# A change to a kernel

A Trainium2 kernel in Tile. Each change is traced through the code before it is run; then its result is given, and at the end why.

## The kernel

This version passes the check below.

~~~python
from contextlib import ExitStack
import concourse.bass as bass
import concourse.tile as tile
from concourse import mybir
from concourse._compat import with_exitstack
from concourse.masks import make_identity
F32 = mybir.dt.float32
I32 = mybir.dt.int32
AF = mybir.ActivationFunctionType
ALU = mybir.AluOpType
AX = mybir.AxisListType
P = 128
SLOT_ENGINES = [mybir.EngineType.SP, mybir.EngineType.PE, mybir.EngineType.DVE]
SYNC = mybir.DependencyQuery.ANY_SYNC
AFTER = mybir.DependencyInfo(mybir.DependencyClass.Sync, mybir.DependencyReason.DATA)
def rows_to_all(ap: bass.AP, n: int) -> bass.AP:
    return bass.AP(tensor=ap.tensor, offset=ap.offset, ap=[[0, P], [1, n]])
@with_exitstack
def kernel_body(
    ctx: ExitStack,
    tc: tile.TileContext,
    x: bass.AP,
    adj: bass.AP,
    w0: bass.AP,
    a0: bass.AP,
    wf: bass.AP,
    bf: bass.AP,
    w1g: bass.AP,
    a1g: bass.AP,
    router: bass.AP,
    w1: bass.AP,
    b1: bass.AP,
    w2: bass.AP,
    b2: bass.AP,
    out: bass.AP,
):
    nc = tc.nc
    B, N, D = x.shape
    E = router.shape[0]
    H = 4
    HD = D // H
    KT = D // P
    NT = N // P
    EPS = 1e-5
    SLOPE0, SLOPE1 = 0.2, 0.01
    CHUNKS = (4,) * 15 + (2, 1)
    ROUTED = sum(CHUNKS)
    assert ROUTED == B - 1
    NTC = max(CHUNKS) * NT
    PAIR = 2 * P
    CAP = ROUTED * NT * P // PAIR + 1
    ROW = D + 4
    TICKS = 3
    const = ctx.enter_context(tc.tile_pool(name="const", bufs=1))
    io = ctx.enter_context(tc.tile_pool(name="io", bufs=2))
    work = ctx.enter_context(tc.tile_pool(name="work", bufs=2))
    small = ctx.enter_context(tc.tile_pool(name="small", bufs=4))
    keep = ctx.enter_context(tc.tile_pool(name="keep", bufs=1))
    psum = ctx.enter_context(tc.tile_pool(name="psum", bufs=2, space=bass.MemoryType.PSUM))
    def bank(name, shape):
        t = psum.tile([P, 2 * D], F32, tag="bank", name=name, bufs=8)
        n = 1
        for s in shape:
            n *= s
        t = t[:, :n]
        if len(shape) == 2:
            t = t.rearrange("p (a b) -> p a b", a=shape[0])
        elif len(shape) == 3:
            t = t.rearrange("p (a b c) -> p a b c", a=shape[0], b=shape[1])
        return t
    x_rows = x.rearrange("b n d -> (b n) d")
    out_rows = out.rearrange("b n d -> (b n) d")
    def load_batch(b):
        t = io.tile([P, NT, D], F32, tag="xin", name=f"xin_{b}", bufs=6)
        nc.sync.dma_start(
            out=t, in_=x_rows[b * N : (b + 1) * N, :].rearrange("(t p) d -> p t d", p=P)
        )
        return t
    AHEAD = 3
    xin = {0: load_batch(0)}
    ident = const.tile([P, P], F32, tag="ident", name="ident")
    make_identity(nc, ident)
    ones = const.tile([P, P], F32, tag="ones", name="ones")
    nc.vector.memset(ones, 1.0)
    mean_w = const.tile([P, P], F32, tag="mean_w", name="mean_w")
    nc.vector.memset(mean_w, 1.0 / D)
    mhalf = const.tile([P, NT], F32, tag="mhalf", name="mhalf")
    nc.vector.memset(mhalf, -0.5)
    adj_i = work.tile([P, NT, N], adj.dtype, tag="z", name="adj_i", bufs=6)
    nc.scalar.dma_start(out=adj_i, in_=adj.rearrange("(t p) j -> p t j", p=P))
    masks = []
    for layer, op in enumerate((ALU.is_gt, ALU.not_equal)):
        mf = work.tile([P, NT, N], F32, tag="xT", name=f"maskf{layer}", bufs=4)
        nc.vector.tensor_scalar(mf, adj_i, 0.0, None, op0=op)
        pm = bank("pm", [NT, N])
        for t in range(NT):
            for j in range(NT):
                nc.tensor.transpose(
                    pm[:, j, t * P : (t + 1) * P], mf[:, t, j * P : (j + 1) * P], ident
                )
        m = const.tile([P, NT, N], F32, tag=f"mask{layer}", name=f"mask{layer}")
        nc.vector.tensor_copy(m, pm)
        masks.append(m)
    def center(w, cols):
        pc = bank("pc", [cols])
        for k in range(KT):
            nc.tensor.matmul(pc, mean_w, w[:, k, :], start=(k == 0), stop=(k == KT - 1))
        for k in range(KT):
            nc.vector.tensor_sub(w[:, k, :], w[:, k, :], pc)
    def gnn_weights(w, a, heads, slope, name):
        d = D // heads
        wx = const.tile([P, KT, heads, d + 3], F32, tag=name, name=name)
        for k in range(KT):
            nc.sync.dma_start(
                out=wx[:, k, :, :d],
                in_=w[k * P : (k + 1) * P, :].rearrange("p (h d) -> p h d", h=heads),
            )
        av = work.tile([P, 2, d], F32, tag="e", name=name + "_a")
        nc.scalar.dma_start(out=av.rearrange("p s d -> p (s d)"), in_=rows_to_all(a, 2 * d))
        prod = work.tile([P, heads, d], F32, tag="hp", name=name + "_p")
        for k in range(KT):
            for s, c in ((0, d + 1), (1, d)):
                nc.vector.tensor_mul(
                    prod, wx[:, k, :, :d], av[:, s : s + 1, :].to_broadcast([P, heads, d])
                )
                nc.vector.tensor_reduce(wx[:, k, :, c : c + 1], prod, AX.X, ALU.add)
            nc.vector.tensor_scalar(
                wx[:, k, :, d + 1 : d + 2], wx[:, k, :, d + 1 : d + 2], 1.0 - slope, None,
                op0=ALU.mult,
            )
            nc.vector.tensor_scalar(
                wx[:, k, :, d + 2 : d + 3], wx[:, k, :, d : d + 1], slope - 1.0, None,
                op0=ALU.mult,
            )
        flat = wx.rearrange("p k h c -> p k (h c)")
        center(flat, heads * (d + 3))
        return flat
    wx0 = gnn_weights(w0, a0, H, SLOPE0, "wx0")
    wx1 = gnn_weights(w1g, a1g, 1, SLOPE1, "wx1")
    wf_in = work.tile([P, KT, D], F32, tag="xT", name="wf_in", bufs=4)
    xin.update({b: load_batch(b) for b in range(1, AHEAD)})
    nc.scalar.dma_start(out=wf_in, in_=wf.rearrange("(t p) i -> p t i", p=P))
    wfT = const.tile([P, KT, D], F32, tag="wfT", name="wfT")
    pw = bank("pw", [KT, D])
    for t in range(KT):
        for k in range(KT):
            nc.tensor.transpose(
                pw[:, k, t * P : (t + 1) * P], wf_in[:, t, k * P : (k + 1) * P], ident
            )
    nc.vector.tensor_copy(wfT, pw)
    center(wfT, D)
    bias_f = const.tile([P, D], F32, tag="bias_f", name="bias_f")
    nc.scalar.dma_start(out=bias_f, in_=rows_to_all(bf, D))
    nc.vector.tensor_scalar(bias_f, bias_f, -1.0, None, op0=ALU.add)
    r_in = work.tile([E, D], F32, tag="x1b", name="r_in")
    nc.scalar.dma_start(out=r_in, in_=router)
    rT = const.tile([P, KT, E], F32, tag="rT", name="rT")
    pr = bank("pr", [KT, E])
    for k in range(KT):
        nc.tensor.transpose(pr[:, k, :], r_in[:, k * P : (k + 1) * P], ident[:E, :E])
    nc.vector.tensor_copy(rT, pr)
    C_B1, WROW = KT * D, KT * D + 64
    WBUFS, XBUFS = 7, 6
    wpack = tc.dram_tile([E, P, WROW], F32, name="wpack")
    w2s = const.tile([P, E, KT * D], F32, tag="w2s", name="w2s")
    b2s = const.tile([P, E, D], F32, tag="b2s", name="b2s")
    def fetch_w1(e):
        wt = io.tile([P, WROW], F32, tag="we", name=f"wt_{e}", bufs=WBUFS)
        nc.vector.memset(wt[:, C_B1:], 0.0)
        nc.sync.dma_start(
            out=wt[:, :C_B1].rearrange("p (k f) -> p k f", k=KT),
            in_=w1[e].rearrange("(k p) f -> p k f", p=P),
        )
        nc.sync.dma_start(
            out=wt[:, C_B1 : C_B1 + KT], in_=b1[e].rearrange("(t p) -> p t", p=P)
        )
        return wt
    def pack_expert(e):
        wt = fetch_w1(e)
        nc.sync.dma_start(
            out=w2s[:, e, :].rearrange("p (k f) -> p k f", k=KT),
            in_=w2[e].rearrange("(k p) f -> p k f", p=P),
        )
        nc.sync.dma_start(out=b2s[:, e, :], in_=rows_to_all(b2[e], D))
        yield 90
        nc.sync.dma_start(out=wpack[e], in_=wt)
    xs_d = tc.dram_tile([(E * CAP + 1) * PAIR, ROW], F32, name="xs")
    fill = const.tile([P, 2, ROW], F32, tag="fill", name="fill")
    nc.gpsimd.memset(fill, 0.0)
    nc.gpsimd.iota(
        fill[:, :, D : D + 1], pattern=[[1, 2], [1, 1]], base=ROUTED * N, channel_multiplier=2,
        allow_small_or_imprecise_dtypes=True,
    )
    nc.vector.memset(fill[:, :, D + 1 : D + 2], -1.0)
    based = []
    def fill_spare():
        nc.sync.dma_start(
            out=xs_d[E * CAP * PAIR :, :].rearrange("(p t) c -> p t c", t=2), in_=fill
        )
        d = nc.sync.dma_start(
            out=out_rows[ROUTED * N :, :].rearrange("(p t) c -> p t c", t=2), in_=fill[:, :, :D]
        )
        tc.add_to_no_dep_group("out", d.ins)
        based.append(d.ins)
        yield 90
    setup = [lambda e=e: pack_expert(e) for e in range(E)] + [fill_spare]
    tri = const.tile([P, P], F32, tag="tri", name="tri")
    nc.gpsimd.memset(tri, 1.0)
    nc.gpsimd.affine_select(
        out=tri, in_=tri, pattern=[[1, P]], base=0, channel_multiplier=-1,
        compare_op=ALU.is_gt, fill=0.0,
    )
    def iota(shape, pattern, base, by_partition, name):
        t = const.tile([P] + shape, F32, tag=name, name=name)
        nc.gpsimd.iota(
            t, pattern=pattern, base=base, channel_multiplier=by_partition,
            allow_small_or_imprecise_dtypes=True,
        )
        return t
    JOBS = 2 * E
    em8 = iota([E], [[1, E]], -E, 0, "em8")
    jrow = iota([JOBS], [[1, JOBS]], 0, 0, "jrow")
    token = iota([NTC], [[P, NTC]], 0, 1, "token")
    region = iota([E], [[CAP, E]], 0, 0, "region")
    scan_mask = const.tile([P, E, NTC], F32, tag="scan_mask", name="scan_mask")
    nc.vector.memset(scan_mask, 1.0)
    nc.vector.memset(scan_mask[:, :, 0:1], 0.0)
    def norm_stats(src):
        stats = small.tile([P, NT, 6], F32, tag="stats", name="stats")
        mv = small.tile([P, NT, 2], F32, tag="mv", name="mv", bufs=6)
        for t in range(NT):
            nc.vector.bn_stats(stats[:, t, :], src[:, t, :])
            nc.vector.bn_aggr(mv[:, t, :], stats[:, t, :])
        rstd = small.tile([P, NT], F32, tag="rstd", name="rstd", bufs=8)
        nc.gpsimd.tensor_scalar_add(rstd, mv[:, :, 1], EPS)
        nc.gpsimd.tensor_tensor(rstd, rstd, mhalf, ALU.pow)
        return mv, rstd
    def transposed(src):
        pt = bank("pt", [KT, N])
        for t in range(NT):
            for k in range(KT):
                nc.tensor.transpose(
                    pt[:, k, t * P : (t + 1) * P], src[:, t, k * P : (k + 1) * P], ident
                )
        dst = work.tile([P, KT, N], F32, tag="xT", name="xT", bufs=4)
        nc.scalar.copy(dst, pt)
        return dst
    def projected(xT, wx, heads, rstd):
        d = D // heads
        pqs = []
        for t in range(NT):
            pq = bank("pq", [heads, d + 3])
            for k in range(KT):
                nc.tensor.matmul(
                    pq.rearrange("p h c -> p (h c)"), xT[:, k, t * P : (t + 1) * P], wx[:, k, :],
                    start=(k == 0), stop=(k == KT - 1),
                )
            pqs.append(pq)
        q = work.tile([P, NT, heads, d + 3], F32, tag=f"q{heads}", name="q",
                       bufs=3 if heads > 1 else 2)
        for t, pq in enumerate(pqs):
            nc.scalar.activation(
                q[:, t, :, d:], pq[:, :, d:], AF.Exp, scale=rstd[:, t : t + 1]
            )
        for t, pq in enumerate(pqs):
            nc.vector.scalar_tensor_tensor(
                q[:, t, :, :d], pq[:, :, :d], rstd[:, t : t + 1],
                q[:, t, :, d : d + 1].to_broadcast([P, heads, d]), op0=ALU.mult, op1=ALU.mult,
            )
        return q
    def scores(q, heads, hs, mask, probs):
        d = D // heads
        pd = bank("pd", [len(hs), N])
        for i, h in enumerate(hs):
            for t in range(NT):
                nc.tensor.transpose(
                    pd[:, i, t * P : (t + 1) * P],
                    q[:, t, h, d + 1 : d + 2].to_broadcast([P, P]), ident,
                )
        for i, h in enumerate(hs):
            z = work.tile([P, NT, N], F32, tag="z", name="z", bufs=6)
            for j in range(NT):
                nc.vector.scalar_tensor_tensor(
                    z[:, j, :], pd[:, i, :], q[:, j, h, d + 2 : d + 3], mask[:, j, :],
                    op0=ALU.max, op1=ALU.mult,
                )
            probs.append(z)
    def attended(q, heads, probs):
        d = D // heads
        pvs = []
        for t in range(NT):
            pv = bank("pv", [heads, d + 1])
            for h, z in enumerate(probs):
                for j in range(NT):
                    nc.tensor.matmul(
                        pv[:, h, :], z[:, j, t * P : (t + 1) * P], q[:, j, h, : d + 1],
                        start=(j == 0), stop=(j == NT - 1),
                    )
            pvs.append(pv)
        rinv = small.tile([P, NT, heads], F32, tag=f"rinv{heads}", name="rinv")
        for t, pv in enumerate(pvs):
            nc.vector.reciprocal(rinv[:, t, :, None], pv[:, :, d : d + 1])
        return pvs, rinv
    def batch_layers(b, c0, xng, lg):
        x0 = xin.pop(b)
        if b + AHEAD < B:
            xin[b + AHEAD] = load_batch(b + AHEAD)
        _, rstd = norm_stats(x0)
        xT = transposed(x0)
        yield 20
        q = projected(xT, wx0, H, rstd)
        yield 10
        probs = []
        scores(q, H, range(0, 2), masks[0], probs)
        yield 10
        scores(q, H, range(2, 4), masks[0], probs)
        yield 50
        pvs, rinv = attended(q, H, probs)
        hp = work.tile([P, NT, D], F32, tag="hp", name="hp")
        for t, pv in enumerate(pvs):
            nc.vector.tensor_tensor(
                hp[:, t, :].rearrange("p (h d) -> p h d", h=H), pv[:, :, :HD],
                rinv[:, t, :, None].to_broadcast([P, H, HD]), ALU.mult,
            )
        yield 20
        ex = work.tile([P, NT, D], F32, tag="e", name="e")
        nc.scalar.activation(ex, hp, AF.Exp)
        x1 = work.tile([P, NT, D], F32, tag="x1", name="x1", bufs=2)
        nc.vector.scalar_tensor_tensor(x1, hp, 0.0, x0, op0=ALU.max, op1=ALU.add)
        nc.vector.scalar_tensor_tensor(x1, ex, 1.0, x1, op0=ALU.min, op1=ALU.add)
        yield 30
        x1b = work.tile([P, NT, D], F32, tag="x1b", name="x1b")
        nc.gpsimd.tensor_add(x1b, x1, bias_f[:, None, :].to_broadcast([P, NT, D]))
        _, rstd = norm_stats(x1)
        xT = transposed(x1)
        yield 70
        pf = bank("pf", [NT, D])
        for t in range(NT):
            for k in range(KT):
                nc.tensor.matmul(
                    pf[:, t, :], xT[:, k, t * P : (t + 1) * P], wfT[:, k, :],
                    start=(k == 0), stop=(k == KT - 1),
                )
        x2 = work.tile([P, NT, D], F32, tag="x2", name="x2", bufs=4)
        for t in range(NT):
            nc.vector.scalar_tensor_tensor(
                x2[:, t, :], pf[:, t, :], rstd[:, t : t + 1], x1b[:, t, :],
                op0=ALU.mult, op1=ALU.add,
            )
        _, rstd = norm_stats(x2)
        yield 60
        xT = transposed(x2)
        yield 20
        q = projected(xT, wx1, 1, rstd)
        yield 10
        probs = []
        scores(q, 1, range(1), masks[1], probs)
        yield 40
        pvs, rinv = attended(q, 1, probs)
        yield 5
        rel = work.tile([P, NT, D], F32, tag="rel", name="rel")
        for t, pv in enumerate(pvs):
            nc.scalar.activation(
                rel[:, t, :], pv[:, 0, :D], AF.Relu, scale=rinv[:, t, :]
            )
        nc.gpsimd.tensor_add(x2, x2, rel)
        yield 60
        mv, rstd = norm_stats(x2)
        yield 15
        by = small.tile([P, 2, NT], F32, tag="by", name="by")
        nc.vector.scalar_tensor_tensor(
            by[:, 0], mv[:, :, 0], -1.0, rstd, op0=ALU.mult, op1=ALU.mult
        )
        nc.vector.tensor_scalar(by[:, 1], rstd, 1.0, None, op0=ALU.add)
        yield 50
        xe = keep.tile([P, NT, ROW], F32, tag="xng", name="xng", bufs=XNG)
        base = work.tile([P, NT, D], F32, tag="base", name="base")
        for t in range(NT):
            nc.scalar.activation(
                xe[:, t, :D], x2[:, t, :], AF.Identity, bias=by[:, 0, t : t + 1],
                scale=rstd[:, t : t + 1],
            )
        for t in range(NT):
            nc.scalar.activation(
                base[:, t, :], x2[:, t, :], AF.Identity, bias=by[:, 0, t : t + 1],
                scale=by[:, 1, t : t + 1],
            )
        xng.append(xe)
        yield 35
        if b < ROUTED:
            d = nc.sync.dma_start(
                out=out_rows[b * N : (b + 1) * N, :].rearrange("(t p) d -> p t d", p=P), in_=base
            )
            tc.declare_no_dep(
                d.ins, query=SYNC, group="out", reason="no row is added to before its chunk has been sent"
            )
            tc.add_to_no_dep_group("out", d.ins)
            based.append(d.ins)
            nc.sync.nop()
        xT = transposed(xe[:, :, :D])
        yield 50
        pl = bank("pl", [NT, E])
        for t in range(NT):
            for k in range(KT):
                nc.tensor.matmul(
                    pl[:, t, :], xT[:, k, t * P : (t + 1) * P], rT[:, k, :],
                    start=(k == 0), stop=(k == KT - 1),
                )
        nc.vector.tensor_copy(lg[:, c0 : c0 + NT, :], pl)
        if b == ROUTED:
            last_batch.update(base=base, xT=xT)
    XNG = 8
    last_batch = {}
    def whole(out, in_):
        big = 1.5 * 2.0**23
        nc.vector.tensor_scalar(out, in_, big, None, op0=ALU.add)
        nc.vector.tensor_scalar(out, out, -big, None, op0=ALU.add)
    def chunk_tile(shape, name, c, bufs=1, dt=F32):
        return keep.tile([P] + shape, dt, tag=name, name=f"{name}_{c}", bufs=bufs)
    def top_two(c, nt, lg):
        rt = lambda shape, name: chunk_tile(shape, name, c)
        vec, tt = nc.vector, nc.vector.tensor_tensor
        emb = em8[:, None, :].to_broadcast([P, nt, E])
        ohs, tops, first, lcur = [], [], None, lg
        for k in range(2):
            top = rt([nt], f"top{k}")
            vec.tensor_reduce(top, lcur, AX.X, ALU.max)
            eq = rt([nt, E], "eq")
            tt(eq, lcur, top[:, :, None].to_broadcast([P, nt, E]), ALU.is_equal)
            tt(eq, eq, emb, ALU.mult)
            least = rt([nt], f"least{k}")
            vec.tensor_reduce(least, eq, AX.X, ALU.min)
            oh = rt([nt, E], f"oh{k}")
            tt(oh, emb, least[:, :, None].to_broadcast([P, nt, E]), ALU.is_equal)
            if k == 0:
                first = least
                l2 = rt([nt, E], "l2")
                vec.scalar_tensor_tensor(l2, oh, -3.0e38, lg, op0=ALU.mult, op1=ALU.add)
                lcur = l2
            ohs.append(oh)
            tops.append(top)
        ed = rt([nt], "ed")
        tt(ed, tops[1], tops[0], ALU.subtract)
        return ohs, first, ed
    def two_weights(c, nt, ed):
        t = chunk_tile([2, nt], "two", c)
        nc.vector.tensor_scalar(t[:, 0], ed, 1.0, None, op0=ALU.add)
        nc.vector.reciprocal(t[:, 0], t[:, 0])
        nc.vector.tensor_tensor(t[:, 1], ed, t[:, 0], ALU.mult)
        nc.vector.tensor_tensor(t[:, 0], t[:, 0], t[:, 1], ALU.subtract)
        return t
    rows = keep.tile([P, E], F32, tag="rows", name="rows")
    used = keep.tile([P, E], F32, tag="used", name="used")
    for t in (rows, used):
        nc.vector.memset(t, 0.0)
    def allot(c, n, last):
        rt = lambda shape, name, bufs=1, dt=F32: chunk_tile(shape, name, c, bufs, dt)
        vec, tt = nc.vector, nc.vector.tensor_tensor
        full = rt([E], "full")
        vec.tensor_scalar(
            full, rows, 1.0 / PAIR, ((PAIR - 1.0 if last else 0.0) - (PAIR - 1.0) / 2) / PAIR,
            op0=ALU.mult, op1=ALU.add,
        )
        whole(full, full)
        wait = rt([E], "wait")
        tt(wait, full, used, ALU.subtract)
        ends = rt([E], "ends")
        vec.tensor_tensor_scan(ends, ones[:, :E], wait, 0.0, ALU.mult, ALU.add)
        start = rt([E], "start")
        tt(start, ends, wait, ALU.subtract)
        shift = rt([E + 1], "shift")
        tt(shift[:, :E], region, used, ALU.add)
        tt(shift[:, :E], shift[:, :E], start, ALU.subtract)
        vec.memset(shift[:, E : E + 1], float(E * CAP))
        past = rt([n, E + 1], "past")
        jb = jrow[:, :n, None].to_broadcast([P, n, E])
        tt(past[:, :, 1:], ends[:, None, :].to_broadcast([P, n, E]), jb, ALU.is_le)
        vec.memset(past[:, :, 0:1], 1.0)
        ef = rt([n], "ef", 4)
        vec.tensor_reduce(ef, past[:, :, 1:], AX.X, ALU.add)
        vec.tensor_scalar(ef, ef, float(E - 1), None, op0=ALU.min)
        mine = rt([n, E + 1], "mine")
        tt(mine[:, :, :E], past[:, :, :E], past[:, :, 1:], ALU.subtract)
        vec.tensor_copy(mine[:, :, E : E + 1], past[:, :, E : E + 1])
        tt(mine, mine, shift[:, None, :].to_broadcast([P, n, E + 1]), ALU.mult)
        pair_of = rt([n], "pair_of")
        vec.tensor_reduce(pair_of, mine, AX.X, ALU.add)
        ids = rt([2, n], "ids", 4, I32)
        vec.tensor_copy(ids[:, 0], ef)
        tt(pair_of, pair_of, jrow[:, :n], ALU.add)
        vec.tensor_scalar(ids[:, 1], pair_of, float(E * CAP), None, op0=ALU.min)
        took = rt([E], "took")
        vec.tensor_scalar(took, start, -1.0, float(n), op0=ALU.mult, op1=ALU.add)
        vec.scalar_tensor_tensor(took, took, 0.0, wait, op0=ALU.max, op1=ALU.min)
        tt(used, used, took, ALU.add)
        return ids, ef
    WHY = "counts of at most E (E - 1 at most), and a pair of the regions or the spare one"
    GROUP = 8
    def expert_pair(j, n, ids, ef, regs, needs):
        i = j % GROUP
        upto = min(j + GROUP, n)
        if i == 0:
            _, regs["e"] = nc.values_load_multi_w_load_instructions(
                ids[0:1, 0, j:upto], engines=[mybir.EngineType.SP], min_val=0, max_val=E - 1,
                skip_runtime_bounds_check_because=WHY,
            )
            _, regs["t"] = nc.values_load_multi_w_load_instructions(
                ids[0:1, 1, j:upto], engines=[mybir.EngineType.SP], min_val=0, max_val=E * CAP,
                skip_runtime_bounds_check_because=WHY,
            )
        e_sp, t_sp = regs["e"][i], regs["t"][i]
        xr = io.tile([P, 2, ROW], F32, tag="xr", name="xr", bufs=XBUFS)
        load = nc.sync.dma_start(
            out=xr,
            in_=xs_d.rearrange("(t p k) c -> t p k c", p=P, k=2)[
                bass.ds(t_sp, 1), :, :, :
            ].rearrange("t p k c -> (t p) k c"),
        )
        tc.add_to_no_dep_group("rows", load.ins)
        for name in needs:
            tc.add_manual_dep(load.ins, name, AFTER, reason="any sent row may lie in the pair")
        yield 90
        we = io.tile([P, WROW], F32, tag="we", name="we", bufs=WBUFS)
        nc.sync.dma_start(
            out=we, in_=wpack[bass.ds(e_sp, 1), :, :].rearrange("e p c -> (e p) c")
        )
        yield 40
        px = bank("px", [KT, PAIR])
        for t in range(2):
            for k in range(KT):
                nc.tensor.transpose(
                    px[:, k, t * P : (t + 1) * P], xr[:, t, k * P : (k + 1) * P], ident
                )
        xT = work.tile([P, KT, PAIR], F32, tag="sT", name="sT", bufs=3)
        nc.scalar.copy(xT, px)
        to = small.tile([P, 2], I32, tag="to", name="to", bufs=8)
        nc.vector.tensor_copy(to[:, :, None], xr[:, :, D : D + 1])
        w = small.tile([P, 2], F32, tag="w", name="w", bufs=8)
        nc.vector.scalar_tensor_tensor(
            w[:, :, None], xr[:, :, D + 1 : D + 2], ef[:, j : j + 1], xr[:, :, D + 2 : D + 3],
            op0=ALU.is_equal, op1=ALU.mult,
        )
        nc.vector.tensor_tensor(w[:, :, None], w[:, :, None], xr[:, :, D + 3 : D + 4], ALU.add)
        yield 30
        hT = hidden(xT, we)
        yield 80
        if i == 0:
            _, regs["x"] = nc.values_load_multi_w_load_instructions(
                ids[0:1, 0, j:upto], engines=[mybir.EngineType.PE, mybir.EngineType.DVE],
                min_val=0, max_val=E - 1, skip_runtime_bounds_check_because=WHY,
            )
        y = result(hT, bass.ds(regs["x"][i], 1))
        yield 2
        for t in range(2):
            nc.scalar.activation(y[:, t, :], y[:, t, :], AF.Copy, scale=w[:, t : t + 1])
        scatters.append((y, to))
    def hidden(xT, we):
        ph = bank("ph", [KT, PAIR])
        for f in range(KT):
            for k in range(KT):
                nc.tensor.matmul(
                    ph[:, f, :], we[:, k * D + f * P : k * D + (f + 1) * P], xT[:, k, :],
                    start=(k == 0), stop=(k == KT - 1),
                )
        hT = work.tile([P, KT, PAIR], F32, tag="hT", name="hT", bufs=3)
        for f in range(KT):
            nc.scalar.activation(
                hT[:, f, :], ph[:, f, :], AF.Gelu, bias=we[:, C_B1 + f : C_B1 + f + 1]
            )
        return hT
    def result(hT, e):
        py = bank("py", [2, D])
        for t in range(2):
            for f in range(KT):
                nc.tensor.matmul(
                    py[:, t, :], hT[:, f, t * P : (t + 1) * P],
                    w2s[:, e, f * D : (f + 1) * D].rearrange("p e c -> p (e c)"),
                    start=(f == 0), stop=(f == KT - 1),
                )
        y = io.tile([P, 2, D], F32, tag="y", name="y", bufs=4)
        nc.vector.tensor_add(y, py, b2s[:, e, :].to_broadcast([P, 2, D]))
        return y
    scatters, added = [], []
    def scatter():
        y, to = scatters.pop(0)
        ds = []
        for t in range(2):
            ds.append(nc.gpsimd.indirect_dma_start(
                out=out_rows, out_offset=bass.IndirectOffsetOnAxis(ap=to[:, t : t + 1], axis=0),
                in_=y[:, t, :], in_offset=None, compute_op=ALU.add,
            ))
            nc.gpsimd.nop()
            before = added[-2:] + based
            tc.declare_no_dep(
                ds[-1].ins, query=SYNC, group="out", keep=before,
                reason="the rows of a pair are all different",
            )
            for ins in before:
                tc.add_manual_dep(ds[-1].ins, ins.name, AFTER, reason="added to before")
        based.clear()
        for d in ds:
            tc.add_to_no_dep_group("out", d.ins)
            added.append(d.ins)
    acc = {}
    def dense_expert(e):
        we = fetch_w1(e)
        for _ in range(2):
            yield 40
        yield 30
        hT = hidden(last_batch["xT"], we)
        yield 80
        y = result(hT, slice(e, e + 1))
        for t in range(NT):
            nc.vector.scalar_tensor_tensor(
                last_batch["base"][:, t, :], y[:, t, :], last_batch["w"][:, t, e : e + 1],
                last_batch["base"][:, t, :], op0=ALU.mult, op1=ALU.add,
            )
        if e == E - 1:
            while scatters or len(added) < 2 * PAIRS:
                yield 99
            d = nc.sync.dma_start(
                out=out_rows[ROUTED * N :, :].rearrange("(t p) d -> p t d", p=P),
                in_=last_batch["base"],
            )
            before = added[-2:] + based
            tc.declare_no_dep(
                d.ins, query=SYNC, group="out", keep=before, reason="every add is in their chain"
            )
            for ins in before:
                tc.add_manual_dep(d.ins, ins.name, AFTER, reason="filling rows were added here")
    active = []
    waiting = []
    sent = []
    def begin(job, rank):
        active.append([rank, len(order), job])
        order.append(job)
    order = []
    def send(xe, at):
        d = nc.gpsimd.indirect_dma_start(
            out=xs_d[: E * CAP * PAIR, :],
            out_offset=bass.IndirectOffsetOnAxis(ap=at, axis=0), in_=xe, in_offset=None,
        )
        tc.declare_no_dep(
            d.ins, query=SYNC, group="rows", reason="sent rows are all different, and none is in a full pair"
        )
        tc.add_to_no_dep_group("rows", d.ins)
        sent.append(d.ins.name)
        nc.gpsimd.nop()
    def route(c, row0, nt, n, last, xng, lg):
        rt = lambda shape, name, bufs=1, dt=F32: chunk_tile(shape, name, c, bufs, dt)
        vec, tt = nc.vector, nc.vector.tensor_tensor
        ohs, first, ed = top_two(c, nt, lg)
        m = rt([E, nt], "m")
        tt(m.rearrange("p e t -> p t e"), ohs[0], ohs[1], ALU.add)
        yield 75
        mf = m.rearrange("p e t -> p (e t)")
        pp = bank("pp", [2, E, nt])
        nc.tensor.matmul(pp[:, 0].rearrange("p e t -> p (e t)"), tri, mf, start=True, stop=True)
        nc.tensor.matmul(pp[:, 1].rearrange("p e t -> p (e t)"), ones, mf, start=True, stop=True)
        both = rt([2, E, nt], "both")
        vec.tensor_copy(both, pp)
        pre, tot = both[:, 0], both[:, 1]
        nc.scalar.activation(ed, ed, AF.Exp)
        run = rt([E, nt], "run")
        if nt == NTC:
            vec.tensor_tensor_scan(
                run.rearrange("p e t -> p (e t)"), scan_mask.rearrange("p e t -> p (e t)"),
                tot.rearrange("p e t -> p (e t)"), 0.0, ALU.mult, ALU.add,
            )
        else:
            for e in range(E):
                vec.tensor_tensor_scan(
                    run[:, e, :], ones[:, :nt], tot[:, e, :], 0.0, ALU.mult, ALU.add
                )
        tt(pre, pre, tot, ALU.subtract)
        tt(pre, pre, run, ALU.add)
        at = rt([E], "at")
        vec.scalar_tensor_tensor(at, region, float(PAIR), rows, op0=ALU.mult, op1=ALU.add)
        tt(pre, pre, at[:, :, None].to_broadcast([P, E, nt]), ALU.add)
        tt(rows[:, :, None], rows[:, :, None], run[:, :, nt - 1 : nt], ALU.add)
        posf = rt([2, nt], "posf")
        for k in range(2):
            tt(ohs[k], ohs[k], pre.rearrange("p e t -> p t e"), ALU.mult)
            vec.tensor_reduce(posf[:, k], ohs[k], AX.X, ALU.add)
        pos = rt([2, nt], "pos", 2, I32)
        vec.tensor_copy(pos, posf)
        yield 75
        r4 = rt([nt, 4], "r4")
        vec.tensor_scalar(r4[:, :, 0:1], token[:, :nt, None], float(row0), None, op0=ALU.add)
        vec.tensor_scalar(r4[:, :, 1:2], first[:, :, None], float(E), None, op0=ALU.add)
        two = two_weights(c, nt, ed)
        for k in range(2):
            vec.tensor_copy(r4[:, :, 2 + k : 3 + k], two[:, k, :, None])
        for i, xe in enumerate(xng):
            vec.tensor_copy(xe[:, :, D:], r4[:, i * NT : (i + 1) * NT, :])
        yield 75
        if n:
            ids, ef = allot(c, n, False)
        if last:
            tt(at, at, run[:, :, nt - 1], ALU.add)
            ends_at = rt([E], "ends_at", 1, I32)
            vec.tensor_copy(ends_at, at)
        yield 95
        mark = len(sent)
        for t in range(nt):
            for k in range(2):
                send(xng[t // NT][:, t % NT, :], pos[:, k, t : t + 1])
            if not last or t % 2:
                yield 95
        needs = sent[mark:]
        if n:
            regs = {}
            waiting.extend(
                lambda j=j: expert_pair(j, n, ids, ef, regs, needs) for j in range(n)
            )
        if last:
            ids2, ef2 = allot(c + 1, FLUSH, True)
            _, ends_sp = nc.values_load_multi_w_load_instructions(
                ends_at[0:1, :], engines=[mybir.EngineType.SP], min_val=0,
                max_val=(E * CAP - 1) * PAIR, skip_runtime_bounds_check_because="rows of a region",
            )
            filled = []
            for e in range(E):
                d = nc.sync.dma_start(
                    out=xs_d[bass.ds(ends_sp[e], PAIR), :].rearrange("(p t) c -> p t c", t=2),
                    in_=fill,
                )
                tc.declare_no_dep(
                    d.ins, query=SYNC, group="rows", reason="filling rows lie behind an expert's last row"
                )
                tc.add_to_no_dep_group("rows", d.ins)
                filled.append(d.ins.name)
                nc.sync.nop()
            yield 95
            regs2 = {}
            waiting.extend(
                lambda j=j: expert_pair(j, FLUSH, ids2, ef2, regs2, filled)
                for j in range(FLUSH)
            )
    def route_last(lg):
        c = len(CHUNKS) + 1
        ohs, _, ed = top_two(c, NT, lg)
        yield 75
        nc.scalar.activation(ed, ed, AF.Exp)
        two = two_weights(c, NT, ed)
        nc.vector.tensor_tensor(two[:, 0], two[:, 0], two[:, 1], ALU.add)
        w = chunk_tile([NT, E], "wd", c)
        for k in range(2):
            nc.vector.tensor_tensor(
                ohs[k], ohs[k], two[:, k, :, None].to_broadcast([P, NT, E]), ALU.mult
            )
        nc.vector.tensor_tensor(w, ohs[0], ohs[1], ALU.add)
        last_batch["w"] = w
        waiting.extend(lambda e=e: dense_expert(e) for e in range(E))
    FLUSH = 2 * (E - 1)
    PAIRS = ROUTED * NT + E - 1
    def jobs():
        b = done = taken = 0
        for c, nb in enumerate(CHUNKS + (1,)):
            nt = nb * NT
            lg = keep.tile([P, nt, E], F32, tag="lg", name=f"lg_{c}", bufs=2)
            xng = []
            row0 = b * N
            done += nt
            n = max(done - (E - 1) - taken, 0)
            taken += n
            for i in range(nb):
                def job(b=b, c=c, i=i, nb=nb, nt=nt, n=n, lg=lg, xng=xng, row0=row0):
                    yield from batch_layers(b, i * NT, xng, lg)
                    if i == nb - 1:
                        yield 65
                        if b == ROUTED:
                            yield from route_last(lg)
                        else:
                            yield from route(c, row0, nt, n, b == ROUTED - 1, xng, lg)
                yield job()
                b += 1
    batches = jobs()
    step, more, credit = 0, True, 0.0
    SETUP_AT = 4
    with tc.manual_schedule():
        while more or active or waiting or scatters:
            phase = step % TICKS
            if phase == 0 and more:
                nxt = next(batches, None)
                more = nxt is not None
                if more:
                    begin(nxt, 40)
            if step >= SETUP_AT and setup:
                begin(setup.pop(0)(), 90)
            if phase == 2:
                credit = min(credit + (2.0 if more else 3.0), 3.0)
                while waiting and credit >= 1.0:
                    credit -= 1.0
                    begin(waiting.pop(0)(), 90)
            if scatters:
                def one():
                    scatter()
                    return
                    yield
                begin(one(), 55 if phase == 1 else 5)
            for entry in sorted(active, key=lambda a: a[:2]):
                entry[0] = next(entry[2], None)
            active[:] = [a for a in active if a[0] is not None]
            step += 1
_INS = [
    "x", "adj", "L0_gnn_W", "L0_gnn_a", "L0_ffn_weight", "L0_ffn_bias", "L1_gnn_W", "L1_gnn_a",
    "L1_ffn_router_w", "L1_ffn_w1", "L1_ffn_b1", "L1_ffn_w2", "L1_ffn_b2",
]
_OUTS = [((64, 256, 256), "float32")]
def kernel(**inputs):
    import numpy as _np
    import concourse.bacc as _bacc
    import concourse.tile as _tile
    from concourse import mybir as _mybir
    from concourse.bass_utils import run_bass_kernel_spmd as _run
    nc = _bacc.Bacc("TRN2", target_bir_lowering=False, num_devices=1)
    arrays, args = {}, []
    for name in _INS:
        a = _np.ascontiguousarray(inputs[name])
        arrays[f"in_{name}_dram"] = a
        args.append(
            nc.dram_tensor(
                f"in_{name}_dram", a.shape, _mybir.dt.from_np(a.dtype), kind="ExternalInput"
            ).ap()
        )
    for i, (shape, dtype) in enumerate(_OUTS):
        dt = _mybir.dt.from_np(_np.dtype(dtype))
        args.append(nc.dram_tensor(f"out_{i}_dram", shape, dt, kind="ExternalOutput").ap())
    with _tile.TileContext(nc) as tc:
        kernel_body(tc, *args)
    r = _run(nc, [arrays], core_ids=[0])
    got = tuple(r.results[0][f"out_{i}_dram"] for i in range(len(_OUTS)))
    return got[0]
~~~

## The check

Each version is built for the chip and then run in the instruction-level simulator with its race detector on. The run must end, and the outputs must be finite and agree with the reference within bounds. A version can fail by a data race, a semaphore race, a deadlock, NaN or inf, wrong values, a read of memory that it has not written, or a refusal by the build. The simulator fills memory that was never written with NaN and refuses most reads of bytes that still belong to an earlier tile. Tile gives a tile its slot at its first write; tiles of one tag take their slots in the order in which the code first writes them, while other ready work may be reordered; a deadlock over slots is found when the kernel is built. The race detector takes semaphore waits and drains, with what follows from them, as order. Queue order serves between TensorE's matmuls and transposes, except in the row-tile case below; on another engine it does not order a compute instruction's write after an earlier compute instruction's read, whatever the distance. It also counts as data races, when nothing orders them, two engines on one PSUM bank and 32-partition quadrant, reads included; two matmuls from different row tiles of one tiling mode into one bank and quadrant; and two Pool instructions in which different Q7 cores both read or both write the same 16 partitions, the cores being counted from each operand's start partition. A wait on an engine's compute instruction covers its earlier compute instructions. Most reads of SBUF or PSUM bytes last written under another tensor's name are refused, padding included.

## Change 1, to the kernel above

~~~diff
--- before.py
+++ after.py
@@ -43,9 +43,10 @@
     NT = N // P
     EPS = 1e-5
     SLOPE0, SLOPE1 = 0.2, 0.01
-    CHUNKS = (4,) * 15 + (2, 1)
+    CHUNKS = (4,) * 12 + (2,) * 6 + (1, 1)
     ROUTED = sum(CHUNKS)
-    assert ROUTED == B - 1
+    DENSE = B - ROUTED
+    assert DENSE > 0
     NTC = max(CHUNKS) * NT
     PAIR = 2 * P
     CAP = ROUTED * NT * P // PAIR + 1
@@ -188,7 +189,7 @@
     fill = const.tile([P, 2, ROW], F32, tag="fill", name="fill")
     nc.gpsimd.memset(fill, 0.0)
     nc.gpsimd.iota(
-        fill[:, :, D : D + 1], pattern=[[1, 2], [1, 1]], base=ROUTED * N, channel_multiplier=2,
+        fill[:, :, D : D + 1], pattern=[[1, 2], [1, 1]], base=(B - 1) * N, channel_multiplier=2,
         allow_small_or_imprecise_dtypes=True,
     )
     nc.vector.memset(fill[:, :, D + 1 : D + 2], -1.0)
@@ -198,7 +199,7 @@
             out=xs_d[E * CAP * PAIR :, :].rearrange("(p t) c -> p t c", t=2), in_=fill
         )
         d = nc.sync.dma_start(
-            out=out_rows[ROUTED * N :, :].rearrange("(p t) c -> p t c", t=2), in_=fill[:, :, :D]
+            out=out_rows[(B - 1) * N :, :].rearrange("(p t) c -> p t c", t=2), in_=fill[:, :, :D]
         )
         tc.add_to_no_dep_group("out", d.ins)
         based.append(d.ins)
@@ -235,14 +236,14 @@
         nc.gpsimd.tensor_scalar_add(rstd, mv[:, :, 1], EPS)
         nc.gpsimd.tensor_tensor(rstd, rstd, mhalf, ALU.pow)
         return mv, rstd
-    def transposed(src):
+    def transposed(src, tag="xT", bufs=4):
         pt = bank("pt", [KT, N])
         for t in range(NT):
             for k in range(KT):
                 nc.tensor.transpose(
                     pt[:, k, t * P : (t + 1) * P], src[:, t, k * P : (k + 1) * P], ident
                 )
-        dst = work.tile([P, KT, N], F32, tag="xT", name="xT", bufs=4)
+        dst = work.tile([P, KT, N], F32, tag=tag, name="xT", bufs=bufs)
         nc.scalar.copy(dst, pt)
         return dst
     def projected(xT, wx, heads, rstd):
@@ -374,7 +375,8 @@
         nc.vector.tensor_scalar(by[:, 1], rstd, 1.0, None, op0=ALU.add)
         yield 50
         xe = keep.tile([P, NT, ROW], F32, tag="xng", name="xng", bufs=XNG)
-        base = work.tile([P, NT, D], F32, tag="base", name="base")
+        dense = b >= ROUTED
+        base = work.tile([P, NT, D], F32, tag="dbase" if dense else "base", name="base")
         for t in range(NT):
             nc.scalar.activation(
                 xe[:, t, :D], x2[:, t, :], AF.Identity, bias=by[:, 0, t : t + 1],
@@ -387,7 +389,7 @@
             )
         xng.append(xe)
         yield 35
-        if b < ROUTED:
+        if not dense:
             d = nc.sync.dma_start(
                 out=out_rows[b * N : (b + 1) * N, :].rearrange("(t p) d -> p t d", p=P), in_=base
             )
@@ -397,7 +399,7 @@
             tc.add_to_no_dep_group("out", d.ins)
             based.append(d.ins)
             nc.sync.nop()
-        xT = transposed(xe[:, :, :D])
+        xT = transposed(xe[:, :, :D], *(("xTd", DENSE) if dense else ()))
         yield 50
         pl = bank("pl", [NT, E])
         for t in range(NT):
@@ -407,15 +409,15 @@
                     start=(k == 0), stop=(k == KT - 1),
                 )
         nc.vector.tensor_copy(lg[:, c0 : c0 + NT, :], pl)
-        if b == ROUTED:
-            last_batch.update(base=base, xT=xT)
+        if dense:
+            dense_batch[b] = dict(base=base, xT=xT)
     XNG = 8
-    last_batch = {}
+    dense_batch = {}
     def whole(out, in_):
         big = 1.5 * 2.0**23
         nc.vector.tensor_scalar(out, in_, big, None, op0=ALU.add)
         nc.vector.tensor_scalar(out, out, -big, None, op0=ALU.add)
-    def chunk_tile(shape, name, c, bufs=1, dt=F32):
+    def chunk_tile(shape, name, c, bufs=2, dt=F32):
         return keep.tile([P] + shape, dt, tag=name, name=f"{name}_{c}", bufs=bufs)
     def top_two(c, nt, lg):
         rt = lambda shape, name: chunk_tile(shape, name, c)
@@ -454,7 +456,7 @@
     for t in (rows, used):
         nc.vector.memset(t, 0.0)
     def allot(c, n, last):
-        rt = lambda shape, name, bufs=1, dt=F32: chunk_tile(shape, name, c, bufs, dt)
+        rt = lambda shape, name, bufs=2, dt=F32: chunk_tile(shape, name, c, bufs, dt)
         vec, tt = nc.vector, nc.vector.tensor_tensor
         full = rt([E], "full")
         vec.tensor_scalar(
@@ -476,7 +478,7 @@
         jb = jrow[:, :n, None].to_broadcast([P, n, E])
         tt(past[:, :, 1:], ends[:, None, :].to_broadcast([P, n, E]), jb, ALU.is_le)
         vec.memset(past[:, :, 0:1], 1.0)
-        ef = rt([n], "ef", 4)
+        ef = rt([n], "ef", 8)
         vec.tensor_reduce(ef, past[:, :, 1:], AX.X, ALU.add)
         vec.tensor_scalar(ef, ef, float(E - 1), None, op0=ALU.min)
         mine = rt([n, E + 1], "mine")
@@ -485,7 +487,7 @@
         tt(mine, mine, shift[:, None, :].to_broadcast([P, n, E + 1]), ALU.mult)
         pair_of = rt([n], "pair_of")
         vec.tensor_reduce(pair_of, mine, AX.X, ALU.add)
-        ids = rt([2, n], "ids", 4, I32)
+        ids = rt([2, n], "ids", 8, I32)
         vec.tensor_copy(ids[:, 0], ef)
         tt(pair_of, pair_of, jrow[:, :n], ALU.add)
         vec.tensor_scalar(ids[:, 1], pair_of, float(E * CAP), None, op0=ALU.min)
@@ -562,7 +564,7 @@
                     ph[:, f, :], we[:, k * D + f * P : k * D + (f + 1) * P], xT[:, k, :],
                     start=(k == 0), stop=(k == KT - 1),
                 )
-        hT = work.tile([P, KT, PAIR], F32, tag="hT", name="hT", bufs=3)
+        hT = work.tile([P, KT, PAIR], F32, tag="hT", name="hT", bufs=5)
         for f in range(KT):
             nc.scalar.activation(
                 hT[:, f, :], ph[:, f, :], AF.Gelu, bias=we[:, C_B1 + f : C_B1 + f + 1]
@@ -583,58 +585,59 @@
     scatters, added = [], []
     def scatter():
         y, to = scatters.pop(0)
-        ds = []
+        before = added[-2:] + based
+        based.clear()
         for t in range(2):
-            ds.append(nc.gpsimd.indirect_dma_start(
+            d = nc.gpsimd.indirect_dma_start(
                 out=out_rows, out_offset=bass.IndirectOffsetOnAxis(ap=to[:, t : t + 1], axis=0),
                 in_=y[:, t, :], in_offset=None, compute_op=ALU.add,
-            ))
+            )
             nc.gpsimd.nop()
-            before = added[-2:] + based
             tc.declare_no_dep(
-                ds[-1].ins, query=SYNC, group="out", keep=before,
+                d.ins, query=SYNC, group="out", keep=before,
                 reason="the rows of a pair are all different",
             )
             for ins in before:
-                tc.add_manual_dep(ds[-1].ins, ins.name, AFTER, reason="added to before")
-        based.clear()
-        for d in ds:
+                tc.add_manual_dep(d.ins, ins.name, AFTER, reason="added to before")
             tc.add_to_no_dep_group("out", d.ins)
             added.append(d.ins)
-    acc = {}
-    def dense_expert(e):
+    def dense_expert(b, e):
+        own = dense_batch[b]
+        yield 90
         we = fetch_w1(e)
-        for _ in range(2):
-            yield 40
+        yield 40
         yield 30
-        hT = hidden(last_batch["xT"], we)
+        hT = hidden(own["xT"], we)
         yield 80
         y = result(hT, slice(e, e + 1))
         for t in range(NT):
             nc.vector.scalar_tensor_tensor(
-                last_batch["base"][:, t, :], y[:, t, :], last_batch["w"][:, t, e : e + 1],
-                last_batch["base"][:, t, :], op0=ALU.mult, op1=ALU.add,
+                own["base"][:, t, :], y[:, t, :], own["w"][:, t, e : e + 1],
+                own["base"][:, t, :], op0=ALU.mult, op1=ALU.add,
             )
         if e == E - 1:
-            while scatters or len(added) < 2 * PAIRS:
+            while b == B - 1 and (scatters or len(added) < 2 * PAIRS):
                 yield 99
             d = nc.sync.dma_start(
-                out=out_rows[ROUTED * N :, :].rearrange("(t p) d -> p t d", p=P),
-                in_=last_batch["base"],
-            )
-            before = added[-2:] + based
+                out=out_rows[b * N : (b + 1) * N, :].rearrange("(t p) d -> p t d", p=P),
+                in_=own["base"],
+            )
+            before = added[-2:] + based if b == B - 1 else []
             tc.declare_no_dep(
-                d.ins, query=SYNC, group="out", keep=before, reason="every add is in their chain"
+                d.ins, query=SYNC, group="out", keep=before,
+                reason="no row is added to here, or every add is in their chain",
             )
             for ins in before:
                 tc.add_manual_dep(d.ins, ins.name, AFTER, reason="filling rows were added here")
+            tc.add_to_no_dep_group("out", d.ins)
+            nc.sync.nop()
     active = []
-    waiting = []
+    waiting, dense_jobs = [], []
     sent = []
     def begin(job, rank):
         active.append([rank, len(order), job])
         order.append(job)
-    order = []
+    order, order_steps = [], []
     def send(xe, at):
         d = nc.gpsimd.indirect_dma_start(
             out=xs_d[: E * CAP * PAIR, :],
@@ -647,7 +650,7 @@
         sent.append(d.ins.name)
         nc.gpsimd.nop()
     def route(c, row0, nt, n, last, xng, lg):
-        rt = lambda shape, name, bufs=1, dt=F32: chunk_tile(shape, name, c, bufs, dt)
+        rt = lambda shape, name, bufs=2, dt=F32: chunk_tile(shape, name, c, bufs, dt)
         vec, tt = nc.vector, nc.vector.tensor_tensor
         ohs, first, ed = top_two(c, nt, lg)
         m = rt([E, nt], "m")
@@ -682,7 +685,7 @@
         for k in range(2):
             tt(ohs[k], ohs[k], pre.rearrange("p e t -> p t e"), ALU.mult)
             vec.tensor_reduce(posf[:, k], ohs[k], AX.X, ALU.add)
-        pos = rt([2, nt], "pos", 2, I32)
+        pos = rt([2, nt], "pos", 4, I32)
         vec.tensor_copy(pos, posf)
         yield 75
         r4 = rt([nt, 4], "r4")
@@ -698,7 +701,7 @@
             ids, ef = allot(c, n, False)
         if last:
             tt(at, at, run[:, :, nt - 1], ALU.add)
-            ends_at = rt([E], "ends_at", 1, I32)
+            ends_at = rt([E], "ends_at", 2, I32)
             vec.tensor_copy(ends_at, at)
         yield 95
         mark = len(sent)
@@ -707,6 +710,8 @@
                 send(xng[t // NT][:, t % NT, :], pos[:, k, t : t + 1])
             if not last or t % 2:
                 yield 95
+                if not last and (len(order_steps) - 1) % TICKS == 0:
+                    yield 95
         needs = sent[mark:]
         if n:
             regs = {}
@@ -737,40 +742,40 @@
                 lambda j=j: expert_pair(j, FLUSH, ids2, ef2, regs2, filled)
                 for j in range(FLUSH)
             )
-    def route_last(lg):
-        c = len(CHUNKS) + 1
+    def route_dense(b, lg):
+        c = len(CHUNKS) + 1 + b - ROUTED
         ohs, _, ed = top_two(c, NT, lg)
         yield 75
         nc.scalar.activation(ed, ed, AF.Exp)
         two = two_weights(c, NT, ed)
         nc.vector.tensor_tensor(two[:, 0], two[:, 0], two[:, 1], ALU.add)
-        w = chunk_tile([NT, E], "wd", c)
+        w = chunk_tile([NT, E], "wd", c, DENSE)
         for k in range(2):
             nc.vector.tensor_tensor(
                 ohs[k], ohs[k], two[:, k, :, None].to_broadcast([P, NT, E]), ALU.mult
             )
         nc.vector.tensor_tensor(w, ohs[0], ohs[1], ALU.add)
-        last_batch["w"] = w
-        waiting.extend(lambda e=e: dense_expert(e) for e in range(E))
+        dense_batch[b]["w"] = w
+        dense_jobs.extend(lambda e=e: dense_expert(b, e) for e in range(E))
     FLUSH = 2 * (E - 1)
     PAIRS = ROUTED * NT + E - 1
     def jobs():
         b = done = taken = 0
-        for c, nb in enumerate(CHUNKS + (1,)):
+        for c, nb in enumerate(CHUNKS + (1,) * DENSE):
             nt = nb * NT
-            lg = keep.tile([P, nt, E], F32, tag="lg", name=f"lg_{c}", bufs=2)
+            lg = keep.tile([P, nt, E], F32, tag="lg", name=f"lg_{c}", bufs=10)
             xng = []
             row0 = b * N
             done += nt
-            n = max(done - (E - 1) - taken, 0)
+            n = max(done - (E - 1) - taken, 0) if b < ROUTED else 0
             taken += n
             for i in range(nb):
                 def job(b=b, c=c, i=i, nb=nb, nt=nt, n=n, lg=lg, xng=xng, row0=row0):
                     yield from batch_layers(b, i * NT, xng, lg)
                     if i == nb - 1:
                         yield 65
-                        if b == ROUTED:
-                            yield from route_last(lg)
+                        if b >= ROUTED:
+                            yield from route_dense(b, lg)
                         else:
                             yield from route(c, row0, nt, n, b == ROUTED - 1, xng, lg)
                 yield job()
@@ -779,7 +784,7 @@
     step, more, credit = 0, True, 0.0
     SETUP_AT = 4
     with tc.manual_schedule():
-        while more or active or waiting or scatters:
+        while more or active or waiting or dense_jobs or scatters:
             phase = step % TICKS
             if phase == 0 and more:
                 nxt = next(batches, None)
@@ -793,12 +798,16 @@
                 while waiting and credit >= 1.0:
                     credit -= 1.0
                     begin(waiting.pop(0)(), 90)
+                for _ in range(2):
+                    if dense_jobs:
+                        begin(dense_jobs.pop(0)(), 90)
             if scatters:
                 def one():
                     scatter()
                     return
                     yield
-                begin(one(), 55 if phase == 1 else 5)
+                begin(one(), 97)
+            order_steps.append(step)
             for entry in sorted(active, key=lambda a: a[:2]):
                 entry[0] = next(entry[2], None)
             active[:] = [a for a in active if a[0] is not None]
~~~

### Trace

1. The hunks in order.
 - `CHUNKS = (4,)*12 + (2,)*6 + (1, 1)`: ROUTED = 48+12+2 = 62, DENSE = 2, CAP = 62·2·128/256+1 = 63.
 - `fill` ids and the spare zero write move to `(B - 1) * N`.
 - `transposed` takes a tag; batches 62 and 63 use `xTd` (2 slots) and `dbase` (2 slots).
 - `dense_batch[b]` replaces `last_batch`.
 - `chunk_tile` bufs go 1→2, `ef`/`ids` 4→8, `pos` 2→4, `lg` 2→10, `hT` 3→5.
 - `scatter` computes `before` once and adds each half to group "out" at once.
 - `dense_expert(b, e)` gets an extra yield and one output DMA per dense batch.
 - Sends get an extra yield on phase 0.
 - `dense_jobs` start two per phase 2; scatters take rank 97.

2. Space, with E = 8 assumed (the input shape is not printed), in bytes per partition.
 - const: four [P,P] 2048, masks 4096, wx 2144+2080, wfT 2048, bias_f 1024, w2s 16384, b2s 8192, fill 2080, the small ones 512. About 40608.
 - io: 12288+16128+12480+8192 = 49088.
 - work: z 12288, xT 8192, e/hp/x1b 12288, q 6432+4160, x1 4096, x2 8192, rel 4096, base 4096, dbase 4096, xTd 4096, sT 6144, hT 10240 = 88416.
 - small: about 1600.
 - keep: xng 16640, lg 2560, chunk tiles with ids, ef and pos about 9664 = 28864.
 - The sum is 208576. The Trainium skill gives about 208 KiB usable. It fits with about 4,200 to spare.

3. Does the routing arithmetic hold? n is 1 for chunk 0, then 8, 4, 2; the sum is 124−7 = 117. FLUSH = 14, and PAIRS = 62·2+7 = 131 = 117+14. `if b < ROUTED else 0` sets n to 0 for dense chunks, and `route_dense` takes no n. An expert holds at most 62 pairs and CAP is 63, so the fill block stays inside its region. `jrow` has 16 entries, enough for 14.

4. Can overlapping chunks spoil `rows` or `used`? Batch b starts at step 3b. `rows` grows in segment 19 and `allot` reads it in segment 21. For neighbours of size 1 the next growth is at 3b+22, after 3b+21. Dense batches never touch `rows`. The FLUSH allot at about 206 therefore sees final counts.

5. Is every sent row waited for? Sends begin at 3b+22 (phase 1), and `(len(order_steps) - 1) % TICKS == 0` equals `step % 3 == 0`, so two t per three steps.
 - Chunk 11 (b=47) sends at 163, 164, 166, ... 173 and extends `waiting` at 175.
 - Chunk 12 (b=49) sends at 169, 170, 172, 173 and also extends at 175, with equal rank and a later begin index, hence after chunk 11.
 - Chunks 17 and 18 both extend at 205, again in order; chunk 19 sends at 205 and extends at 206.
 - `needs = sent[mark:]` holds at least the own sends, and earlier chunks' loads, with their waits, sit earlier on the SP queue. FLUSH loads come after chunk 19's. Order kept.

6. Are `xng` slots enough? xe of batch i is written at 3i+15, its slot again at 3i+39. In chunk 11 the first batch (44) is reused at 171 and last sent at 164; the last batch (47) at 180 against 173. Enough. `pos` of chunk 11 lives 160 to 173; four chunks later is 184.

7. `ids` and `ef`: chunks 11 and 12 put 12 pairs in `waiting` at 175, drained by about 191, finished by about 195. Chunk 12's slot is taken again by the FLUSH allot at 206, chunk 11's by chunk 19 at 204. The values are loaded into registers in groups of at most 8, in begin order, so `regs` is not overwritten early.

8. Do `we` and `hT` hold? Per period at most 3 routed and 2 dense. `we` is written in phase 0 and last read by `hidden` in phase 2: 5 of 7. `hT` lives phase 2 to phase 0: 5 of 5. `sT` is routed only: 3 of 3.

9. Does `y` (4 slots) deadlock? After step 192 credit gives 3 pairs per period. Results come at T (phase 0, rank 80), the activation at T+1, scatters at T+2, T+3, T+4, now rank 97. At T+3 the old y2 and y3 are still unscattered when three new results are written, so the third waits for y2's scatter, emitted later in that same step.
 - What does that scatter need? y2's activation (T+1), `to`, the previous two adds and `based`: all earlier, none behind the blocked DVE add.
 - What sits before it on Pool? At phase 0 after rank 80 no ungated send remains, since the extra yield skips phase 0; batch 63's Pool add at 201 has rank 5 and needs only earlier work.
 - With dense jobs (results from 210) a dense y may wait for y3's scatter at T+4; by then sends (last at 205) and batch layers (last 207) are over, so Pool holds only scatters.
 - Therefore it is a stall, not a cycle. `to` and `w` peak at 7 of 8.

10. Can the scatter halves collide? d0 now joins "out" before d1 is declared, so d1 does not wait for d0. Each half names different `to[:, t]` rows. A pair belongs to one expert, which a token enters once; fill ids `(B - 1) * N + 2p + t` are 256 distinct values, outside routed tokens. Rows are disjoint. The next pair keeps `added[-2:]`, both halves, so read-modify-writes of a repeated token between pairs stay chained. `based` is consumed once, before clearing, and the chain carries it on.

11. Dense outputs. Batch 62 writes rows 62·256 on; no fill id or routed token lands there, so `before = []` loses nothing; its wait for `own["base"]` is no dependency on a member of "out". Batch 63 waits `len(added) < 262` and then the last two adds, which also cover the spare zero write. Its eight DVE updates of `base` run in begin order, e = 7 last. `wd`, `dbase` and `xTd` each have two slots for two batches, and `dense_batch[b]["w"]` is set before the jobs are queued.

12. Weighing: nothing found fails for certain. The riskiest new access is the pair of concurrent accumulating scatters, closed by the distinct `to` rows and `before = added[-2:] + based`. The next risk is `y` with four slots under rank 97, closed by scatters depending only on earlier work; a slot order stricter than stated would make it a build deadlock. Space is tight but positive. The forecast is a pass.

Verdict before the run: it passes the check (chance of passing: 77 in 100).

### Result

The version passed the check. It also gave the right result on a Trainium2 chip.

## Why change 1 passed

A near version deadlocked:

~~~text
DeadlockException: Deadlock detected!
Tile pos_13_16371 (needed by I-16372, InstTensorCopy from kernel.py::689) is waiting for a slot of tag 'pos' of pool 'keep' (bufs=2); all of that tag's slots are held by pos_11_14971, pos_12_15663.
If the tiles on a line above must be live at the same time, raise bufs= for their tag or give some of them another tag.
  line 839, in kernel: with _tile.TileContext(nc) as tc:
~~~

From that version to this one (the hunks that bear on the fault; 7 others are left out):

~~~diff
--- before.py
+++ after.py
@@ -686,5 +686,5 @@
             tt(ohs[k], ohs[k], pre.rearrange("p e t -> p t e"), ALU.mult)
             vec.tensor_reduce(posf[:, k], ohs[k], AX.X, ALU.add)
-        pos = rt([2, nt], "pos", 2, I32)
+        pos = rt([2, nt], "pos", 4, I32)
         vec.tensor_copy(pos, posf)
         yield 75
@@ -711,5 +711,5 @@
             if not last or t % 2:
                 yield 95
-                if not last and (len(order_steps) % TICKS) == 0:
+                if not last and (len(order_steps) - 1) % TICKS == 0:
                     yield 95
         needs = sent[mark:]
~~~

The tightest place is `pos` at the switch from chunks of four batches to chunks of two. In the near version, chunk 11 (last batch 47) writes `pos_11` at step 160 and sends at steps 163 to 174. `pos_12` is written at 166 and sends from 169. Chunk 13 (last batch 51) writes `pos_13` at 172, rank 75, while both are unfinished. With `rt([2, nt], "pos", 2, I32)` no slot is free, which is what the message prints.

Why this stall is a cycle is likely as follows. The DVE write waits for chunk 11's send at 174. On Pool, that send stands behind batch 56's `norm_stats` (174, rank 30), which needs DVE work queued behind the blocked write.

The line that answers this message is `pos = rt([2, nt], "pos", 4, I32)`: `pos_13` takes a third slot, and `pos_15` arrives only at 184. The condition `(len(order_steps) - 1) % TICKS == 0` also moves chunk 11's last send to 173. That move alone with two slots is not run. The rule, slots given at first write and a slot deadlock found at build, comes from the check and the message.

The starting kernel also had two slots. Its short chunks came last, with little batch work left on Pool, likely only a stall.

The trace in hindsight. The forecast was right. Step 6 covered `pos`: chunk 11's `pos` lives 160 to 173 and the fourth-next write is at 184. It did not run the near miss at 172, where three `pos` tiles are live.

Step 9 is false in "batch layers (last 207)": batch 63 starts at 189 and ends `batch_layers` at 206; 207 is `route_dense`. Its argument stands. Step 9 also counts `w` wrongly: `to` is held until the scatter and peaks at 7, but `w` is last read by the activation at T+1 (rank 2), before the next three are written (rank 40), so in the order of the code it peaks at 3. Step 1 is wrong that `dense_expert` gets an extra yield: three yields still precede `hidden`, with one of them, now `yield 90`, placed before `fetch_w1(e)`. In step 11 the eight updates of `base` are sixteen DVE instructions, `NT` = 2 for each of eight experts. None of these changes the verdict. The other recounted numbers hold: 208576 bytes, 117 and 131 pairs, 175 and 205 for extending `waiting`.

Step 2 assumed E = 8, which is not printed. The build settles the space and the four `y` slots; the result settles the scatter halves for the tested inputs.

To carry over. When chunk sizes shrink midway, write down the step of each slot's first write and last read across the change of size, and check whether the blocked engine feeds work queued ahead of the read that would free the slot.
